# A change to a kernel

A Trainium2 kernel in raw Bass for eight cores. Each change is traced through the code before it is run; then its result is given, and at the end why.

## The inputs

From the reference program:

~~~python
kernel_name = 'mk_recurrent_d1_jaxref_4096_84cf19'
def setup_inputs(seed: int = 0):
    np.random.seed(seed)
    _w = jnp.asarray
    def _L0_attn_setup():
        import math
        import jax, jax.numpy as jnp
        import numpy as np
        NUM_HEADS = 32
        HIDDEN = 4096
        HEAD_DIM = HIDDEN // NUM_HEADS
        NEG_INF = -1e+30
        def _alibi_slopes(n: int) -> jnp.ndarray:
            cp2 = 2 ** math.floor(math.log2(n))
            base = 2.0 ** (-2.0 ** (-(math.log2(cp2) - 3)))
            slopes = base ** np.arange(1, cp2 + 1, dtype=np.float64)
            if cp2 != n:
                extra_base = 2.0 ** (-2.0 ** (-(math.log2(2 * cp2) - 3)))
                rem = min(cp2, n - cp2)
                extra = extra_base ** np.arange(1, 1 + 2 * rem, 2, dtype=np.float64)
                slopes = np.concatenate([slopes, extra])
            return jnp.asarray(slopes, dtype=jnp.float32)
        key = jax.random.key(seed)
        k1, k2, k3 = jax.random.split(key, 3)
        B, S = (2, 2048)
        hidden_states = jax.random.normal(k1, (B, S, HIDDEN), dtype=jnp.float32)
        Wqkv = jax.random.normal(k2, (HIDDEN, NUM_HEADS * HEAD_DIM + 2 * HEAD_DIM), dtype=jnp.float32) * 0.02
        Wo = jax.random.normal(k3, (HIDDEN, HIDDEN), dtype=jnp.float32) * 0.02
        return {'hidden_states': hidden_states, 'Wqkv': Wqkv, 'Wo': Wo}
    _L0_attn_in = _L0_attn_setup()
    def _L0_ffn_setup():
        import jax, jax.numpy as jnp
        import numpy as np
        HIDDEN = 4096
        INTER = 11008
        SPARSITY = 0.5
        def _ternary_weight(key, out_dim, in_dim, sparsity):
            k_mask, k_sign = jax.random.split(key)
            nonzero = jax.random.bernoulli(k_mask, 1.0 - sparsity, (out_dim, in_dim))
            sign = jnp.where(jax.random.bernoulli(k_sign, 0.5, (out_dim, in_dim)), 1.0, -1.0)
            return (nonzero * sign).astype(jnp.float32)
        key = jax.random.key(seed)
        kx, kg, ku, kd, ksg, ksu, ksd = jax.random.split(key, 7)
        x = jax.random.normal(kx, (4, 2048, HIDDEN), dtype=jnp.float32)
        Wg = _ternary_weight(kg, INTER, HIDDEN, SPARSITY)
        Wu = _ternary_weight(ku, INTER, HIDDEN, SPARSITY)
        Wd = _ternary_weight(kd, HIDDEN, INTER, SPARSITY)
        ag = jax.random.uniform(ksg, (INTER,), dtype=jnp.float32, minval=0.5, maxval=1.5) / np.sqrt(HIDDEN)
        au = jax.random.uniform(ksu, (INTER,), dtype=jnp.float32, minval=0.5, maxval=1.5) / np.sqrt(HIDDEN)
        ad = jax.random.uniform(ksd, (HIDDEN,), dtype=jnp.float32, minval=0.5, maxval=1.5) / np.sqrt(INTER)
        return {'x': x, 'Wg': Wg, 'Wu': Wu, 'Wd': Wd, 'ag': ag, 'au': au, 'ad': ad}
    _L0_ffn_in = _L0_ffn_setup()
    _d = {
        "L0_attn_hidden_states": _L0_attn_in["hidden_states"],
        "L0_attn_Wqkv": _L0_attn_in["Wqkv"],
        "L0_attn_Wo": _L0_attn_in["Wo"],
        "L0_ffn_Wg": _L0_ffn_in["Wg"],
        "L0_ffn_Wu": _L0_ffn_in["Wu"],
        "L0_ffn_Wd": _L0_ffn_in["Wd"],
        "L0_ffn_ag": _L0_ffn_in["ag"],
        "L0_ffn_au": _L0_ffn_in["au"],
        "L0_ffn_ad": _L0_ffn_in["ad"],
    }
    _x0 = _d["L0_attn_hidden_states"]
    _d["L0_attn_hidden_states"] = jax.random.normal(jax.random.fold_in(jax.random.key(seed), 1), (2, 4096, 4096), dtype=_x0.dtype)
    del _x0
    return _d
~~~

## The kernel

This version passes the check below. Parts that the changes do not touch are left out, as marked.

~~~python
import math
from contextlib import ExitStack
import numpy as np
import concourse.bass as bass
import concourse.mybir as mybir
from concourse.bass_utils import run_bass_kernel_spmd
F32 = mybir.dt.float32
BF16 = mybir.dt.bfloat16
AF = mybir.ActivationFunctionType
ALU = mybir.AluOpType
AX = mybir.AxisListType
B, S, HID, NH, DH, INTER = 2, 4096, 4096, 32, 128, 11008
HC = HID // 128
IC = INTER // 128
NBLK = S // 128
OWN = 32
TQ = NBLK * OWN
OTH = 128 - OWN
SCALE = 1.0 / math.sqrt(DH)
EPS = 1e-5
NEG = -1e30
NU = 2 * NH
SLOTS = 32
BOFF = 6
WOFF = BOFF + 4
RING = 4
TAIL = 5
FIRST = 12
LNM = 14
def _alibi_slopes(n=NH):
    cp2 = 2 ** math.floor(math.log2(n))
    base = 2.0 ** (-(2.0 ** (-(math.log2(cp2) - 3))))
    slopes = base ** np.arange(1, cp2 + 1, dtype=np.float64)
    if cp2 != n:
        extra_base = 2.0 ** (-(2.0 ** (-(math.log2(2 * cp2) - 3))))
        rem = min(cp2, n - cp2)
        extra = extra_base ** np.arange(1, 1 + 2 * rem, 2, dtype=np.float64)
        slopes = np.concatenate([slopes, extra])
    return slopes.astype(np.float64)
SLOPES = _alibi_slopes()
NCH = (16, 32)
def width(half, c):
    return 512 - 32 * (c - 16 * half) if c >= 16 * half else 512
UOFF = ([], [])
UTOT = []
# ... lines 46 to 51 left out
def cum(n):
    return 48 * (n // 2) + 16 * (n % 2)
def rcum(n):
    return 12 * (n // 2) + 4 * (n % 2)
def slot_chunk(n, t):
    if n < 0 or n >= NU:
        return None
    if n % 2 == 1:
        return t
    return t // 2 if t % 2 == 0 else None
M = {}
_c = 16512
def _put(name, nbytes):
    global _c
    M[name] = _c
    _c = (_c + nbytes + 31) // 32 * 32
# ... lines 68 to 89 left out
M["xtile"] = 101760
# ... lines 91 to 106 left out
WDP = ((0, 22), (22, 44), (44, 65), (65, 86))
HLOADS = [("hA", 0, 10), ("hA", 10, 20), ("hA", 20, 30), ("hA", 30, 40),
          ("hB", 40, 49), ("hB", 49, 58),
          ("hC", 58, 67), ("hC", 67, 76), ("hC", 76, 86)]
S_BK = (4, 5)
PV_BK, RS_BK = 6, 7
def main_items():
    ffn = [(kind, ic) for ic in range(IC) for kind in ("g", "u")]
    items, done = ffn[:FIRST] + [("q", 0)], FIRST
    start = 32 * (FIRST + 1)
    total = 32 * (len(ffn) + NH - TAIL) - start
    for h in range(1, NH):
        at = start + int(total * (2 * h - 0.7) / (NU + 1.3))
        upto = (at // 32 - 1 - h) // 2 * 2
        items += ffn[done:upto] + [("q", h)]
        done = upto
    return items + ffn[done:]
ITEMS = main_items()
NPAIR = 32 * len(ITEMS)
def other_runs(x):
    runs, o = [], 256 * x
    while o < 256 * (x + 1):
        blk, r = o // OTH, o % OTH
        n = min(OTH - r, 256 * (x + 1) - o)
        whole = (256 * (x + 1) - o) // OTH
        if r == 0 and whole > 1:
            runs.append((o - 256 * x, whole * OTH, blk, 0, whole))
            o += whole * OTH
        else:
            runs.append((o - 256 * x, n, blk, r, 1))
            o += n
    return runs
def x_buf(i):
    return i % 3 if i < 8 else i % 2
def x_turn(i):
    return sum(x_buf(j) == x_buf(i) for j in range(i + 1))
def x_after(i):
    return next((j for j in range(i + 1, 32) if x_buf(j) == x_buf(i)), None)
def s_banks(sched):
    uses = [ev for ev in sched if ev[0] in ("a", "top", "spr", "cmb")]
    return uses, {use: k for k, use in enumerate(uses)}
def schedule():
    ev = []
    pos, released, pending = 0, 0, []
    def main(upto):
        nonlocal pos
        if upto > pos:
            ev.append(("m", pos, upto))
            pos = upto
    def release():
        nonlocal released
        if pending:
            ev.append(("gate", pending.pop()))
        while released < pos // 32:
            if ITEMS[released][0] == "u" and pending:
                ev.append(("gate", pending.pop()))
            ev.append(("rel", released))
            if ITEMS[released][0] == "g":
                pending.append(released)
            released += 1
    def turn(i, pairs, last):
        for g in range(8):
            if g == 7 and i + 1 < 32:
                ev.append(("ln", i + 1))
            ev.append(("tr", i, g))
            release()
            main(pos + (pairs if g < 7 else last))
    ev.append(("ln", 0))
    for i in range(8):
        ev.append(("nm", i))
        if i >= 4:
            ev.append(("mh", (i - 4) // 2, 0, 16 * (i % 2), 16 * (i % 2) + 16))
        turn(i, 0, 0)
        if i in (3, 7):
            ev.append(("kv", i // 4))
    ev.append(("mh", 0, 1, 0, 32))
    ev.append(("mh", 1, 1, 0, 32))
    pos = 64
    for i in range(8, 32):
        ev.append(("nm", i))
        turn(i, 1, LNM - 7)
        if i % 2 == 1:
            ev.append(("kv", 2 + (i - 8) // 2))
    for q in range(8):
        ev.append(("vt", q))
        main(pos + 1)
    main(32 * (FIRST + 1))
    release()
    last = 32 * (NU + 1) + WOFF + 5
    plan, cost, cols = [], [], []
    for g in range(last):
        p, t = g // 32, g % 32
        head, mid, tail, w, pe = [], [], [], 350, 0
        wn, wc = (g - WOFF) // 32 - 1, slot_chunk((g - WOFF) // 32 - 1, (g - WOFF) % 32)
        if t == WOFF % 32 and 1 <= p - 1 <= NU:
            head += [("pvc", p - 2), ("rh", p - 2)]
        c = slot_chunk(p, t)
        if c is not None:
            head.append(("a", p, c))
            w += 350 + int(1.04 * width(p % 2, c))
            pe += width(p % 2, c)
        if g >= 1:
            c0 = slot_chunk((g - 1) // 32, (g - 1) % 32)
            if c0 is not None:
                mid.append(("g", (g - 1) // 32, c0))
        if t == 0 and p % 2 == 0 and p // 2 + 1 < NH and p < NU:
            mid.append(("hb", p // 2 + 1))
        if t == 3 and 1 <= p <= NU:
            mid.append(("mx", p - 1))
            w += 1300
        if t == WOFF + 1 and 1 <= p - 1 <= NU:
            mid.append(("rl", p - 2))
            w += 700
        if t == WOFF + 4 and 1 <= p - 1 <= NU:
            mid.append(("nrm", p - 2))
            w += 4200
        bn, bc = (g - BOFF) // 32 - 1, slot_chunk((g - BOFF) // 32 - 1, (g - BOFF) % 32)
        if bc is not None:
            mid.append(("b", bn, bc))
            w += 160 + int(1.04 * width(bn % 2, bc))
# ... lines 227 to 250 left out
    for (before, behind), w, pe in zip(plan, cost, cols):
# ... lines 252 to 264 left out
def build_nc():
    nc = bass.Bass("TRN2", target_bir_lowering=False)
    def din(name, shape):
        return nc.dram_tensor(name, shape, F32, kind="ExternalInput").ap()
# ... lines 269 to 272 left out
    wkv4 = din("wkv4", [2, 128, HC, 128])
# ... lines 274 to 283 left out
    outT = nc.dram_tensor("outT", [HC, 128, TQ], F32, kind="ExternalOutput").ap()
    h_d = nc.dram_tensor("h_d", [IC, 128, TQ], BF16, kind="Internal").ap()
    at_d = nc.dram_tensor("at_d", [NH, 128, TQ], BF16, kind="Internal").ap()
    s_d = nc.dram_tensor("s_d", [HC, 128, TQ], F32, kind="Internal").ap()
    def sb(name, shape, dt, at=None, off=0):
        return nc.alloc_sbuf_tensor_at(name, shape, dt, offset=M[at or name] + off).ap()
    ones_bf = sb("ones_bf", [128, 128], BF16)
# ... lines 291 to 299 left out
    mv = sb("mv", [128, 2, 2], F32)
    varp = sb("varp", [128, 2, 1], F32)
    lcol = sb("lcol", [128, 2, 1], F32)
    rstd = sb("rstd", [128, 2, 1], F32)
# ... lines 304 to 306 left out
    xn = sb("xn", [128, HC, TQ], BF16)
# ... lines 308 to 320 left out
    i32 = sb("i32", [128, 128], BF16)
    wring = sb("wring", [128, RING, HC, 128], BF16)
    sgs = sb("sgs", [128, 2, 512], F32)
    hst = sb("hst", [128, 2, TQ], BF16)
    xtile = [sb(f"xtile{i}", [128, HID], F32, at="xtile", off=i * 16384) for i in (0, 1)]
    xtile.append(sb("xtile2", [128, HID], F32, at="xcv"))
    xntok = sb("xntok", [128, HID], BF16)
    vT = sb("vT", [128, S], BF16)
    wkv = sb("wkv", [128, 2, HC, 128], BF16)
    xcv = sb("xcv", [128, HC, 256], BF16)
    atT = sb("atT", [128, NH, TQ], BF16)
    wo = sb("wo", [128, 2, HC, 128], BF16)
# ... lines 333 to 338 left out
    sE = sb("sE", [128, 2, 512], F32)
    xE = sb("xE", [128, 2, 512], F32)
    def hview(ic, half):
        reg = "hA" if ic < 40 else "hB" if ic < 58 else "hC"
        t, o = hreg[reg]
        return t[:, ic - o, 512 * half:512 * half + 512]
    ktv = ktsb.rearrange("d (j r) -> d j r", r=128)
    vTv = vT.rearrange("d (j r) -> d j r", r=128)
    P = nc.alloc_psum_tensor("P", [128, 8, 512], F32).ap()
    est = ExitStack()
    SM = {}
    names = ["c0", "c1", "c2", "c3", "c4", "c5", "c6", "c7", "ones",
             "x0", "x1", "x2", "bs", "mvs", "stat", "ln", "rstd", "xn", "trp", "trev", "wkv", "kv",
             "kve", "vtp", "vte",
             "qt", "skp", "s", "u", "mk", "ac", "acc", "tm", "mxr", "mh", "mx",
             "mbp", "mbe", "w", "p", "pv", "rs", "pvc", "rh", "rl", "rt", "cbe", "rz", "at", "atd",
             "w0", "w1", "w2", "w3", "fm", "sil", "gg", "cs", "h", "hd0", "hd1",
             "atl", "wo0", "wo1", "om", "oa", "ob", "sd0", "sd1",
             "wd0", "wd1", "wd2", "wd3", "ea", "dm", "gE", "gs", "o", "sl0", "sl1",
             "xl0", "xl1", "out0", "out1"]
    names += [f"hl{j}" for j in range(len(HLOADS))]
    for s_ in names:
        SM[s_] = est.enter_context(nc.semaphore("s_" + s_))
    sched = schedule()
    s_uses, s_turn = s_banks(sched)
    def s_bank(*use):
        return P[:, S_BK[s_turn[use] % 2], :]
    with nc.Block() as block:
        @block.sync
        def _(q):
# ... lines 369 to 372 left out
            def x_load(i):
                src = (x_own[i * 128:(i + 1) * 128, :] if i < 8
                       else x_oth[(i - 8) * 128:(i - 7) * 128, :])
                q.dma_start(xtile[x_buf(i)][:], src).then_inc(SM[f"x{x_buf(i)}"], 16)
            def at_store(m):
                q.wait_ge(SM["at"], m + 1)
                q.dma_start(at_d[m // 2, :, 512 * (m % 2):512 * (m % 2) + 512], at[:]
                            ).then_inc(SM["atd"], 16)
                if m == NU - 1:
                    q.wait_ge(SM["atd"], 16 * NU)
                    q.wait_ge(SM["pv"], cum(NU))
                    q.wait_ge(SM["rs"], rcum(NU))
                    for j in range(8):
                        q.dma_start(atT[:, 4 * j:4 * j + 4, :],
                                    at_d[4 * j:4 * j + 4, :, :].rearrange("h d t -> d h t")
                                    ).then_inc(SM["atl"], 16)
            def h_store(ic):
                q.wait_ge(SM["h"], ic + 1)
                q.dma_start(h_d[ic, :, :], hst[:, ic % 2, :]).then_inc(SM[f"hd{ic % 2}"], 16)
            x_load(0)
            x_load(1)
            x_load(2)
            for ev in sched:
                if ev[0] == "nm" and x_after(ev[1]) is not None:
                    q.wait_ge(SM["xn"], ev[1] + 1)
                    x_load(x_after(ev[1]))
                elif ev[0] == "nrm":
                    at_store(ev[1])
                elif ev[0] == "rel" and ITEMS[ev[1]][0] == "u":
                    h_store(ITEMS[ev[1]][1])
            q.wait_ge(SM["hd0"], 16 * 43)
            q.wait_ge(SM["hd1"], 16 * 43)
            q.wait_ge(SM["fm"], len(ITEMS))
            for j, (reg, lo, hi) in enumerate(HLOADS[:6]):
                t, o = hreg[reg]
                q.dma_start(t[:, lo - o:hi - o, :],
                            h_d[lo:hi, :, :].rearrange("c p t -> p c t")
                            ).then_inc(SM[f"hl{j}"], 16)
            for oc in range(HC):
                q.wait_ge(SM["oa"], oc + 1)
                q.wait_ge(SM["ob"], oc + 1)
                q.dma_start(s_d[oc, :, :], sst[:, oc % 2, :]).then_inc(SM[f"sd{oc % 2}"], 16)
            for j, (reg, lo, hi) in enumerate(HLOADS):
                if j >= 6:
                    t, o = hreg[reg]
                    q.dma_start(t[:, lo - o:hi - o, :],
                                h_d[lo:hi, :, :].rearrange("c p t -> p c t")
                                ).then_inc(SM[f"hl{j}"], 16)
            q.wait_ge(SM["sd0"], 16 * 16)
# ... lines 422 to 431 left out
                                ).then_inc(SM[f"sl{half}"], 16)
                    if e >= 2:
                        q.wait_ge(SM[f"out{half}"], 16 * oc)
                    q.dma_start(xE[:, half, :], x_ownT[oc, :, 512 * half:512 * half + 512]
                                ).then_inc(SM[f"xl{half}"], 16)
            q.wait_ge(SM["out0"], 16 * HC)
            q.wait_ge(SM["out1"], 16 * HC)
        @block.gpsimd
        def _(g):
            g.dma_start(I_bf[:], ident[:, :]).then_inc(SM["c6"], 16)
            g.wait_ge(SM["x1"], 16)
            for f in range(2):
                g.dma_start(wkv[:, f, :, :], wkv4[f, :, :, :]).then_inc(SM["wkv"], 16)
            for k, (kind, idx) in enumerate(ITEMS):
                if k == 0:
                    g.wait_ge(SM["x0"], 32)
                elif k == 2:
                    g.wait_ge(SM["x0"], 48)
                elif k >= RING:
                    g.wait_ge(SM["fm"], k - RING + 1)
                src = {"q": wq4, "g": wg4, "u": wu4}[kind][idx, :, :, :]
                g.dma_start(wring[:, k % RING, :, :], src).then_inc(SM[f"w{k % RING}"], 16)
            g.wait_ge(SM["at"], NU)
            for oc in range(HC):
                if oc >= 2:
                    g.wait_ge(SM["om"], oc - 1)
                g.dma_start(wo[:, oc % 2, :, :], wo4[oc, :, :, :]
                            ).then_inc(SM[f"wo{oc % 2}"], 16)
            g.wait_ge(SM["om"], HC)
            for oc in range(HC):
                for pc, (lo, hi) in enumerate(WDP):
                    if oc >= 1:
                        g.wait_ge(SM["dm"], 4 * (oc - 1) + pc + 1)
                    g.dma_start(wd[:, pc, 0:hi - lo, :], wd4[oc, :, lo:hi, :]
                                ).then_inc(SM[f"wd{pc}"], 16)
        @block.tensor
        def _(t):
            t.wait_ge(SM["c6"], 16)
            t.wait_ge(SM["c0"], 16)
            t.wait_ge(SM["ones"], 3)
            def tr(i, g):
                k = 8 * i + g
                t.wait_ge(SM["xn"], i + 1)
                if k >= 2:
                    t.wait_ge(SM["trev"], k - 1)
                for c in range(4):
                    cc = 4 * g + c
                    ins = t.matmul(P[:, S_BK[k % 2], c * 128:(c + 1) * 128],
                                   xntok[:, cc * 128:(cc + 1) * 128], I_bf[:],
                                   start=True, stop=True)
                ins.then_inc(SM["trp"], 1)
            def kv(x):
                t.wait_ge(SM["wkv"], 32)
                t.wait_ge(SM["trev"], 32 * (x + 1) if x < 2 else 64 + 16 * (x - 1))
                if x >= 1:
                    t.wait_ge(SM["kve"], 2 * x)
                for f in range(2):
                    for cc in range(HC):
                        if x < 2:
                            out = P[:, (PV_BK, RS_BK)[f], :]
                            rhs = xn[:, cc, 512 * x:512 * x + 512]
                        else:
                            out = P[:, (PV_BK, RS_BK)[f], 0:256]
                            rhs = xcv[:, cc, :]
                        ins = t.matmul(out, wkv[:, f, cc, :], rhs,
                                       start=(cc == 0), stop=(cc == HC - 1))
                    ins.then_inc(SM["kv"], 1)
            def vt(q):
                t.wait_ge(SM["kve"], 28)
                if q >= 2:
                    t.wait_ge(SM["vte"], q - 1)
                else:
                    t.wait_ge(SM["trev"], 256)
                for c in range(4):
                    j = 4 * q + c
                    ins = t.matmul(P[:, S_BK[q % 2], c * 128:(c + 1) * 128],
                                   vT[:, j * 128:(j + 1) * 128], I_bf[:], start=True, stop=True)
                ins.then_inc(SM["vtp"], 1)
            def main_half(k, half, lo, hi):
                if lo == 0:
                    t.wait_ge(SM[f"w{k % RING}"], 16)
                    t.wait_ge(SM["trev"], 32 * (half + 1))
                for cc in range(lo, hi):
                    ins = t.matmul(P[:, 2 * k + half, :], wring[:, k, cc, :],
                                   xn[:, cc, 512 * half:512 * half + 512],
                                   start=(cc == 0), stop=(cc == HC - 1))
                if half == 1 and hi == HC:
                    ins.then_inc(SM["fm"], 1)
            def main(lo, hi):
                for p in range(lo, hi):
                    k, cc = p // 32, p % 32
                    st = 2 * (k % 2)
                    if cc == 0:
                        t.wait_ge(SM[f"w{k % RING}"], 16 * (k // RING + 1))
                        if k >= 2:
                            kind, idx = ITEMS[k - 2]
                            t.wait_ge(SM[{"q": "qt", "g": "gg", "u": "h"}[kind]], idx + 1)
                    for half in range(2):
                        ins = t.matmul(P[:, st + half, :], wring[:, k % RING, cc, :],
                                       xn[:, cc, 512 * half:512 * half + 512],
                                       start=(cc == 0), stop=(cc == HC - 1))
                    if cc == HC - 1:
                        ins.then_inc(SM["fm"], 1)
            def take_bank(*use):
                k = s_turn[use]
                if k >= 2:
# ... lines 538 to 542 left out
                    elif prev[0] == "spr":
                        t.wait_ge(SM["mbe"], prev[1] + 1)
                    else:
                        t.wait_ge(SM["cbe"], prev[1] + 1)
                return s_bank(*use)
            def score(n, c):
                h, half = n // 2, n % 2
                N = width(half, c)
                if c == 0:
                    t.wait_ge(SM["qt"], h + 1)
                    if n == 0:
                        t.wait_ge(SM["vte"], 8)
                bank = take_bank("a", n, c)
                t.matmul(bank[:, 0:N], ktsb[:, c * 128:(c + 1) * 128],
                         qt[:, h % 2, 512 * half + 512 - N:512 * half + 512],
                         start=True, stop=True).then_inc(SM["s"], 1)
            def weigh(n, c):
                half = n % 2
                N = width(half, c)
                first, last_c = c == 0, c == NCH[half] - 1
                t.wait_ge(SM["p"], cum(n) + c + 1)
                if first and n >= 1:
                    t.wait_ge(SM["pvc"], n)
                pr = pb[half][:, 2 * UOFF[half][c]:2 * UOFF[half][c] + N]
                t.matmul(P[:, PV_BK, 512 - N:512], vk[:, c, :], pr, start=first, stop=last_c
                         ).then_inc(SM["pv"], 1)
            def row_sums(n, r):
# ... lines 570 to 572 left out
                work = [(c, c % 4, r == 0 and (half == 1 or c == 0), ones_bf[:, 0:32])
                        for c in range(4 * r, 4 * r + 4)]
                if half == 0 and r == 0:
                    work[1:1] = [(0, g, True, zz[:]) for g in (1, 2, 3)]
                for c, g, first, wts in work:
                    N = width(half, c)
                    o = 2 * UOFF[half][c]
                    ins = t.matmul(P[32 * g:32 * g + 32, RS_BK, 512 - N:512], wts,
                                   pb[half][:, o:o + N], start=first, stop=(c >= NCH[half] - 4))
                ins.then_inc(SM["rs"], 1)
            def combine(n):
                t.wait_ge(SM["rl"], n + 1)
                bank = take_bank("cmb", n)
                t.matmul(bank, i32[:], at[:], start=True, stop=False)
                t.matmul(bank, i32[:], rlo[:], start=False, stop=True).then_inc(SM["rt"], 1)
            def top(n):
                t.wait_ge(SM["acc"], n + 1)
                bank = take_bank("top", n)
                for b in range(4):
                    ins = t.transpose(bank[:, b * 128:(b + 1) * 128],
                                      acc[:, n % 2, b * 128:(b + 1) * 128], idf[:])
                ins.then_inc(SM["tm"], 1)
            def spread(n):
                t.wait_ge(SM["mx"], n + 1)
                bank = take_bank("spr", n)
                for b in range(4):
                    o = bank[:, b * 128:(b + 1) * 128]
                    t.matmul(o, mhi[:, b:b + 1].to_broadcast([128, 128]), I_bf[:],
                             start=True, stop=False)
                    ins = t.matmul(o, mlo[:, b:b + 1].to_broadcast([128, 128]), I_bf[:],
                                   start=False, stop=True)
                ins.then_inc(SM["mbp"], 1)
            for ev in sched:
                if ev[0] == "tr":
                    tr(ev[1], ev[2])
                elif ev[0] == "kv":
                    kv(ev[1])
                elif ev[0] == "vt":
                    vt(ev[1])
                elif ev[0] == "mh":
                    main_half(*ev[1:])
                elif ev[0] == "m":
                    main(ev[1], ev[2])
                elif ev[0] == "a":
                    score(ev[1], ev[2])
                elif ev[0] == "top":
                    top(ev[1])
                elif ev[0] == "spr":
                    spread(ev[1])
                elif ev[0] == "cmb":
                    combine(ev[1])
                elif ev[0] == "w":
                    weigh(ev[1], ev[2])
# ... lines 626 to 630 left out
            for oc in range(HC):
                t.wait_ge(SM[f"wo{oc % 2}"], 16 * (oc // 2 + 1))
                if oc >= 4:
                    t.wait_ge(SM["oa"], oc - 3)
                    t.wait_ge(SM["ob"], oc - 3)
                for cc in range(NH):
                    for half in range(2):
                        ins = t.matmul(P[:, (2 * oc + half) % 8, :], wo[:, oc % 2, cc, :],
                                       atT[:, cc, 512 * half:512 * half + 512],
                                       start=(cc == 0), stop=(cc == NH - 1))
                ins.then_inc(SM["om"], 1)
            t.wait_ge(SM["oa"], HC)
            t.wait_ge(SM["ob"], HC)
            first_ic = {lo: j for j, (_, lo, _) in enumerate(HLOADS)}
            for oc in range(HC):
                if oc >= 4:
                    t.wait_ge(SM["gE"], 2 * oc - 6)
                for pc, (lo, hi) in enumerate(WDP):
                    t.wait_ge(SM[f"wd{pc}"], 16 * (oc + 1))
                    for ic in range(lo, hi):
                        if oc == 0 and ic in first_ic:
                            t.wait_ge(SM[f"hl{first_ic[ic]}"], 16)
                        for half in range(2):
                            ins = t.matmul(P[:, 2 * (oc % 4) + half, :], wd[:, pc, ic - lo, :],
                                           hview(ic, half), start=(ic == 0), stop=(ic == IC - 1))
                            if ic == IC - 1 and half == 0:
                                ins.then_inc(SM["ea"], 1)
                    ins.then_inc(SM["dm"], 1)
        @block.vector
        def _(v):
# ... lines 661 to 666 left out
            nac = [0]
            def ln(i):
                v.wait_ge(SM[f"x{x_buf(i)}"], 16 * x_turn(i))
                for j in range(8):
                    ins = v.bn_stats(bst[:, i % 2, j * 6:(j + 1) * 6],
                                     xtile[x_buf(i)][:, j * 512:(j + 1) * 512])
                ins.then_inc(SM["bs"], 1)
                v.wait_ge(SM["bs"], i + 1)
                v.bn_aggr(mv[:, i % 2, :], bst[:, i % 2, :]).then_inc(SM["mvs"], 1)
                v.wait_ge(SM["mvs"], i + 1)
                v.tensor_scalar_add(varp[:, i % 2, :], mv[:, i % 2, 1:2], EPS
                                    ).then_inc(SM["stat"], 1)
            def nm(i):
                v.wait_ge(SM["rstd"], i + 1)
                if i >= 1:
                    v.wait_ge(SM["trp"], 8 * i)
                v.tensor_scalar(xntok[:], xtile[x_buf(i)][:], mv[:, i % 2, 0:1],
                                rstd[:, i % 2, 0:1], ALU.subtract, ALU.mult
                                ).then_inc(SM["xn"], 1)
            def head_bias(h):
                v.tensor_scalar(skp[:, h % 2, :], kpos[:], float(SLOPES[h]), None, ALU.mult
                                ).then_inc(SM["skp"], 1)
            def shift(n, c):
                half = n % 2
                N = width(half, c)
                o = UOFF[half][c]
                if c == 0:
                    v.wait_ge(SM["mbe"], n + 1)
                    v.wait_ge(SM["ac"], cum(n + 1))
                v.tensor_tensor(ub[half][:, o:o + N], ub[half][:, o:o + N],
                                mb[:, n % 2, 512 - N:512], ALU.subtract).then_inc(SM["w"], 1)
            def masked(n, c):
                o = UOFF[n % 2][c]
                v.wait_ge(SM["u"], cum(n) + c + 1)
                v.tensor_tensor(ub[n % 2][:, o:o + OWN], ub[n % 2][:, o:o + OWN], mask[:],
                                ALU.add).then_inc(SM["mk"], 1)
            def greatest(n, c):
                half = n % 2
                N = width(half, c)
# ... lines 706 to 710 left out
                if c == 0:
                    if n >= 2:
                        v.wait_ge(SM["tm"], n - 1)
                    ins = v.tensor_copy(acc[:, n % 2, :], ub[half][:, o:o + N])
                else:
                    v.wait_ge(SM["ac"], nac[0])
                    ins = v.tensor_tensor(acc[:, n % 2, 512 - N:512],
                                          acc[:, n % 2, 512 - N:512], ub[half][:, o:o + N],
                                          ALU.max)
                ins.then_inc(SM["ac"], 1)
                nac[0] += 1
                if c == NCH[half] - 1:
                    v.wait_ge(SM["ac"], nac[0])
                    v.nop().then_inc(SM["acc"], 1)
            def top(n):
                v.wait_ge(SM["tm"], n + 1)
                if n >= 1:
                    v.wait_ge(SM["mbp"], n)
                v.tensor_reduce(mx[:], s_bank("top", n).rearrange("p (b k) -> p b k", k=128),
                                AX.X, ALU.max).then_inc(SM["mxr"], 1)
                v.wait_ge(SM["mxr"], n + 1)
                v.tensor_copy(mhi[:], mx[:]).then_inc(SM["mh"], 1)
                v.wait_ge(SM["mh"], n + 1)
                v.tensor_tensor(mlo[:], mx[:], mhi[:], ALU.subtract).then_inc(SM["mx"], 1)
            def sums_low(m):
                v.wait_ge(SM["rh"], m + 1)
                v.tensor_tensor(rlo[:], P[:, RS_BK, :], at[:], ALU.subtract
                                ).then_inc(SM["rl"], 1)
            def norm(m):
                v.wait_ge(SM["cbe"], m + 1)
                v.reciprocal(rz[:], rz[:]).then_inc(SM["rz"], 1)
                v.wait_ge(SM["rz"], m + 1)
                v.wait_ge(SM["pvc"], m + 1)
                v.tensor_tensor(at[:], pvs[:], rz[:], ALU.mult).then_inc(SM["at"], 1)
            def gate(k, ic):
                st = 2 * (k % 2)
                v.wait_ge(SM["sil"], ic + 1)
                v.scalar_tensor_tensor(sgs[:, :, :], sgs[:, :, :], 1.0, P[:, st:st + 2, :],
                                       ALU.add, ALU.mult).then_inc(SM["gg"], 1)
            def ffn(k, ic):
                st = 2 * (k % 2)
                v.wait_ge(SM["fm"], k + 1)
                v.wait_ge(SM["gg"], ic + 1)
                if ic >= 2:
                    v.wait_ge(SM[f"hd{ic % 2}"], 16 * (ic // 2))
                v.scalar_tensor_tensor(hst[:, ic % 2, :].rearrange("p (b k) -> p b k", k=512),
                                       P[:, st:st + 2, :], au_t[:, ic:ic + 1],
                                       sgs[:, :, :], ALU.mult, ALU.mult
                                       ).then_inc(SM["h"], 1)
            v.wait_ge(SM["c1"], 16)
            v.wait_ge(SM["c2"], 16)
            v.tensor_scalar(ag_t[:], ag_t[:], 0.5, None, ALU.mult).then_inc(SM["cs"], 1)
            v.wait_ge(SM["cs"], 1)
            v.tensor_tensor(au_t[:], au_t[:], ag_t[:], ALU.mult).then_inc(SM["cs"], 1)
            v.wait_ge(SM["cs"], 2)
            head_bias(0)
            for ev in sched:
                if ev[0] == "ln":
                    ln(ev[1])
                elif ev[0] == "nm":
                    nm(ev[1])
                elif ev[0] == "k":
                    masked(ev[1], ev[2])
                elif ev[0] == "g":
                    greatest(ev[1], ev[2])
                elif ev[0] == "hb":
                    head_bias(ev[1])
                elif ev[0] == "b":
                    shift(ev[1], ev[2])
                elif ev[0] == "mx":
                    top(ev[1])
                elif ev[0] == "rl":
                    sums_low(ev[1])
                elif ev[0] == "nrm":
                    norm(ev[1])
                elif ev[0] == "gate":
                    gate(ev[1], ITEMS[ev[1]][1])
                elif ev[0] == "rel" and ITEMS[ev[1]][0] == "u":
                    ffn(ev[1], ITEMS[ev[1]][1])
            for oc in range(HC):
# ... lines 791 to 802 left out
                v.wait_ge(SM[f"xl{half}"], 16 * (oc + 1))
                v.tensor_tensor(xE[:, half, :], xE[:, half, :], sE[:, half, :], ALU.add
                                ).then_inc(SM["o"], 1)
        @block.scalar
        def _(s):
            s.wait_ge(SM["cs"], 2)
            s.wait_ge(SM["c3"], 16)
            def ln(i):
                s.wait_ge(SM["stat"], i + 1)
                s.activation(lcol[:, i % 2, :], varp[:, i % 2, :], AF.Ln).then_inc(SM["ln"], 1)
                s.wait_ge(SM["ln"], i + 1)
                if i >= 2:
                    s.wait_ge(SM["xn"], i - 1)
                s.activation(rstd[:, i % 2, :], lcol[:, i % 2, :], AF.Exp, scale=-0.5
                             ).then_inc(SM["rstd"], 1)
            def tr(i, g):
                k = 8 * i + g
                s.wait_ge(SM["trp"], k + 1)
                if i < 8:
                    dst = xn[:, 4 * g:4 * g + 4, i * 128:(i + 1) * 128]
                else:
                    x = (i - 8) // 2
                    if x >= 1 and i % 2 == 0 and g == 0:
                        s.wait_ge(SM["kv"], 2 * (x + 2))
                    dst = xcv[:, 4 * g:4 * g + 4, 128 * (i % 2):128 * (i % 2) + 128]
                s.activation(dst, P[:, S_BK[k % 2], :].rearrange("p (c t) -> p c t", t=128),
                             AF.Copy).then_inc(SM["trev"], 1)
            def kv(x):
                for f, dst in ((0, ktv), (1, vTv)):
                    s.wait_ge(SM["kv"], 2 * x + f + 1)
                    bk = (PV_BK, RS_BK)[f]
                    if x < 2:
                        d = dst[:, 16 * x:16 * x + 16, 0:OWN]
                        src = P[:, bk, :].rearrange("d (j r) -> d j r", r=OWN)
                        ins = s.activation(d, src, AF.Copy)
                    else:
                        for first, n, blk, r, nb in other_runs(x - 2):
                            d = dst[:, blk:blk + nb, OWN + r:OWN + r + n // nb]
                            src = P[:, bk, first:first + n].rearrange("d (j r) -> d j r", j=nb)
                            ins = s.activation(d, src, AF.Copy)
                    ins.then_inc(SM["kve"], 1)
            def vt(q):
                s.wait_ge(SM["vtp"], q + 1)
                s.activation(vk[:, 4 * q:4 * q + 4, :],
                             P[:, S_BK[q % 2], :].rearrange("p (c d) -> p c d", d=128),
                             AF.Copy).then_inc(SM["vte"], 1)
            def qt_out(k, h):
                s.wait_ge(SM["fm"], k + 1)
                if h >= 2:
                    s.wait_ge(SM["s"], 48 * (h - 1))
                s.activation(qt[:, h % 2, :].rearrange("p (b k) -> p b k", k=512),
                             P[:, 2 * (k % 2):2 * (k % 2) + 2, :], AF.Copy,
                             scale=SCALE).then_inc(SM["qt"], 1)
            def biased(n, c):
                h, half = n // 2, n % 2
                N = width(half, c)
                o = UOFF[half][c]
                s.wait_ge(SM["s"], cum(n) + c + 1)
                if c == 0:
                    s.wait_ge(SM["skp"], h + 1)
                if n >= 2:
                    s.wait_ge(SM["pv"], cum(n - 2) + c + 1)
                    s.wait_ge(SM["rs"], rcum(n - 2) + c // 4 + 1)
                s.activation(ub[half][:, o:o + N], s_bank("a", n, c)[:, 0:N], AF.Identity,
                             bias=skp[:, h % 2, c:c + 1]).then_inc(SM["u"], 1)
            def expo(n, c):
                half = n % 2
                N = width(half, c)
                o = UOFF[half][c]
                s.wait_ge(SM["w"], cum(n) + c + 1)
                s.activation(pb[half][:, 2 * o:2 * o + N], ub[half][:, o:o + N], AF.Exp
                             ).then_inc(SM["p"], 1)
            def weighed(m):
                s.wait_ge(SM["pv"], cum(m + 1))
                if m >= 1:
                    s.wait_ge(SM["at"], m)
                s.activation(pvs[:], P[:, PV_BK, :], AF.Copy).then_inc(SM["pvc"], 1)
            def sums_high(m):
                s.wait_ge(SM["rs"], rcum(m + 1))
                if m >= 1:
                    s.wait_ge(SM["atd"], 16 * m)
                s.activation(at[:], P[:, RS_BK, :], AF.Copy).then_inc(SM["rh"], 1)
            def sums_out(m):
                s.wait_ge(SM["rt"], m + 1)
                s.activation(rz[:], s_bank("cmb", m), AF.Copy).then_inc(SM["cbe"], 1)
            def spread(n):
                s.wait_ge(SM["mbp"], n + 1)
                s.activation(mb[:, n % 2, :], s_bank("spr", n), AF.Copy).then_inc(SM["mbe"], 1)
            def ffn(k, ic):
                st = 2 * (k % 2)
                s.wait_ge(SM["fm"], k + 1)
                if ic >= 1:
                    s.wait_ge(SM["h"], ic)
                s.activation(sgs[:, :, :], P[:, st:st + 2, :], AF.Tanh,
                             scale=ag_t[:, ic:ic + 1]).then_inc(SM["sil"], 1)
            for ev in sched:
                if ev[0] == "ln":
                    ln(ev[1])
                elif ev[0] == "tr":
                    tr(ev[1], ev[2])
                elif ev[0] == "kv":
                    kv(ev[1])
                elif ev[0] == "vt":
                    vt(ev[1])
                elif ev[0] == "a":
                    biased(ev[1], ev[2])
                elif ev[0] == "b":
                    expo(ev[1], ev[2])
                elif ev[0] == "pvc":
# ... lines 912 to 916 left out
                elif ev[0] == "spr":
                    spread(ev[1])
                elif ev[0] == "rel" and ITEMS[ev[1]][0] == "q":
                    qt_out(ev[1], ITEMS[ev[1]][1])
                elif ev[0] == "rel" and ITEMS[ev[1]][0] == "g":
                    ffn(ev[1], ITEMS[ev[1]][1])
            for oc in range(HC):
# ... lines 924 to 928 left out
            for e in range(2 * HC):
                oc, half = e // 2, e % 2
                if half == 0:
                    s.wait_ge(SM["ea"], oc + 1)
                else:
                    s.wait_ge(SM["dm"], 4 * oc + 4)
                if e >= 1:
# ... lines 936 to 943 left out
def _rows(c):
    b, p = c // 4, c % 4
    blk = 128 * np.arange(NBLK)[:, None]
    own = blk + OWN * p + np.arange(OWN)[None, :]
    rest = np.concatenate([np.arange(OWN * p), np.arange(OWN * (p + 1), 128)])
    return b, own.reshape(-1), (blk + rest[None, :]).reshape(-1)
# ... lines 950 to 956 left out
    def lay(a):
        return np.ascontiguousarray(a)
# ... lines 959 to 985 left out
def _unstage(c, oT):
    b, own, _ = _rows(c)
    return oT.reshape(HID, TQ).T, b, own
def kernel(**inputs):
    in_maps = _stage(inputs)
    nc = build_nc()
    res = run_bass_kernel_spmd(nc, in_maps, core_ids=list(range(8)))
    y = np.empty((B, S, HID), np.float32)
    for c in range(8):
        rows, b, own = _unstage(c, res.results[c]["outT"])
        y[b, own] = rows
    return y
~~~

## The check

Each version is built for the chip and then run in the instruction-level simulator with its race detector on. The run must end, and the outputs must be finite and agree with the reference within bounds. A version can fail by a data race, a semaphore race, a deadlock, NaN or inf, wrong values, a read of memory that it has not written, or a refusal by the build. The simulator fills memory that was never written with NaN and refuses most reads of bytes that still belong to an earlier tile. The race detector takes semaphore waits and drains, with what follows from them, as order. Queue order serves between TensorE's matmuls and transposes, except in the row-tile case below; on another engine it does not order a compute instruction's write after an earlier compute instruction's read, whatever the distance. It also counts as data races, when nothing orders them, two engines on one PSUM bank and 32-partition quadrant, reads included; two matmuls from different row tiles of one tiling mode into one bank and quadrant; and two Pool instructions in which different Q7 cores both read or both write the same 16 partitions, the cores being counted from each operand's start partition. A wait on an engine's compute instruction covers its earlier compute instructions. Most reads of SBUF or PSUM bytes last written under another tensor's name are refused, padding included.

## Change 1, to the kernel above

~~~diff
--- before.py
+++ after.py
@@ -25,8 +25,8 @@
 WOFF = BOFF + 4
 RING = 4
 TAIL = 5
-FIRST = 12
-LNM = 14
+FIRST = 14
+LNM = 20
 def _alibi_slopes(n=NH):
     cp2 = 2 ** math.floor(math.log2(n))
     base = 2.0 ** (-(2.0 ** (-(math.log2(cp2) - 3))))
@@ -164,29 +164,39 @@
             if ITEMS[released][0] == "g":
                 pending.append(released)
             released += 1
-    def turn(i, pairs, last):
+    def turn(i, behind):
+        ev.append(("nm", i, 0))
+        ev.append(("nm", i, 1))
+        if i + 1 < 32:
+            ev.append(("ln", i + 1))
         for g in range(8):
-            if g == 7 and i + 1 < 32:
-                ev.append(("ln", i + 1))
+            if i >= 8 and g == 4 and i + 1 < 32:
+                ev.append(("dev", i + 1))
             ev.append(("tr", i, g))
             release()
-            main(pos + (pairs if g < 7 else last))
+            behind(g)
+        if i < 8:
+            ev.append(("dev", i + 1))
+    def keys_values(x, first, per):
+        def behind(g):
+            for j in range(first + g * per, first + (g + 1) * per, 4):
+                ev.append(("kvp", x, j // 32, j % 32, j % 32 + 4))
+            if first + (g + 1) * per == 64:
+                ev.append(("kv", x))
+        return behind
+    def pairs(g):
+        main(pos + (2 if g < 7 else LNM - 14))
     ev.append(("ln", 0))
+    ev.append(("dev", 0))
     for i in range(8):
-        ev.append(("nm", i))
-        if i >= 4:
-            ev.append(("mh", (i - 4) // 2, 0, 16 * (i % 2), 16 * (i % 2) + 16))
-        turn(i, 0, 0)
-        if i in (3, 7):
-            ev.append(("kv", i // 4))
-    ev.append(("mh", 0, 1, 0, 32))
-    ev.append(("mh", 1, 1, 0, 32))
-    pos = 64
+        turn(i, keys_values(0, 32 * (i - 5), 4) if i in (5, 6) else lambda g: None)
     for i in range(8, 32):
-        ev.append(("nm", i))
-        turn(i, 1, LNM - 7)
+        turn(i, keys_values(1, 0, 8) if i == 8 else pairs)
         if i % 2 == 1:
-            ev.append(("kv", 2 + (i - 8) // 2))
+            x = 2 + (i - 8) // 2
+            ev.append(("kvp", x, 0, 0, 32))
+            ev.append(("kvp", x, 1, 0, 32))
+            ev.append(("kv", x))
     for q in range(8):
         ev.append(("vt", q))
         main(pos + 1)
@@ -348,7 +358,7 @@
     est = ExitStack()
     SM = {}
     names = ["c0", "c1", "c2", "c3", "c4", "c5", "c6", "c7", "ones",
-             "x0", "x1", "x2", "bs", "mvs", "stat", "ln", "rstd", "xn", "trp", "trev", "wkv", "kv",
+             "x0", "x1", "x2", "bs", "mvs", "stat", "ln", "rstd", "xn", "trp", "trev", "wkv0", "wkv1", "kv",
              "kve", "vtp", "vte",
              "qt", "skp", "s", "u", "mk", "ac", "acc", "tm", "mxr", "mh", "mx",
              "mbp", "mbe", "w", "p", "pv", "rs", "pvc", "rh", "rl", "rt", "cbe", "rz", "at", "atd",
@@ -393,8 +403,8 @@
             x_load(1)
             x_load(2)
             for ev in sched:
-                if ev[0] == "nm" and x_after(ev[1]) is not None:
-                    q.wait_ge(SM["xn"], ev[1] + 1)
+                if ev[0] == "nm" and ev[2] == 1 and x_after(ev[1]) is not None:
+                    q.wait_ge(SM["xn"], 2 * ev[1] + 2)
                     x_load(x_after(ev[1]))
                 elif ev[0] == "nrm":
                     at_store(ev[1])
@@ -441,13 +451,11 @@
             g.dma_start(I_bf[:], ident[:, :]).then_inc(SM["c6"], 16)
             g.wait_ge(SM["x1"], 16)
             for f in range(2):
-                g.dma_start(wkv[:, f, :, :], wkv4[f, :, :, :]).then_inc(SM["wkv"], 16)
+                g.dma_start(wkv[:, f, :, :], wkv4[f, :, :, :]).then_inc(SM[f"wkv{f}"], 16)
             for k, (kind, idx) in enumerate(ITEMS):
-                if k == 0:
-                    g.wait_ge(SM["x0"], 32)
-                elif k == 2:
-                    g.wait_ge(SM["x0"], 48)
-                elif k >= RING:
+                if k < RING:
+                    g.wait_ge(SM[f"x{k % 2}"], 48 + 16 * (k // 2))
+                else:
                     g.wait_ge(SM["fm"], k - RING + 1)
                 src = {"q": wq4, "g": wg4, "u": wu4}[kind][idx, :, :, :]
                 g.dma_start(wring[:, k % RING, :, :], src).then_inc(SM[f"w{k % RING}"], 16)
@@ -471,7 +479,7 @@
             t.wait_ge(SM["ones"], 3)
             def tr(i, g):
                 k = 8 * i + g
-                t.wait_ge(SM["xn"], i + 1)
+                t.wait_ge(SM["xn"], 2 * i + 1 + g // 4)
                 if k >= 2:
                     t.wait_ge(SM["trev"], k - 1)
                 for c in range(4):
@@ -480,21 +488,22 @@
                                    xntok[:, cc * 128:(cc + 1) * 128], I_bf[:],
                                    start=True, stop=True)
                 ins.then_inc(SM["trp"], 1)
-            def kv(x):
-                t.wait_ge(SM["wkv"], 32)
-                t.wait_ge(SM["trev"], 32 * (x + 1) if x < 2 else 64 + 16 * (x - 1))
-                if x >= 1:
-                    t.wait_ge(SM["kve"], 2 * x)
-                for f in range(2):
-                    for cc in range(HC):
-                        if x < 2:
-                            out = P[:, (PV_BK, RS_BK)[f], :]
-                            rhs = xn[:, cc, 512 * x:512 * x + 512]
-                        else:
-                            out = P[:, (PV_BK, RS_BK)[f], 0:256]
-                            rhs = xcv[:, cc, :]
-                        ins = t.matmul(out, wkv[:, f, cc, :], rhs,
-                                       start=(cc == 0), stop=(cc == HC - 1))
+            def kv(x, f, lo, hi):
+                if lo == 0:
+                    t.wait_ge(SM[f"wkv{f}"], 16)
+                    t.wait_ge(SM["trev"], 32 * (x + 1) if x < 2 else 64 + 16 * (x - 1))
+                    if x >= 1:
+                        t.wait_ge(SM["kve"], 2 * x - 1 + f)
+                for cc in range(lo, hi):
+                    if x < 2:
+                        out = P[:, (PV_BK, RS_BK)[f], :]
+                        rhs = xn[:, cc, 512 * x:512 * x + 512]
+                    else:
+                        out = P[:, (PV_BK, RS_BK)[f], 0:256]
+                        rhs = xcv[:, cc, :]
+                    ins = t.matmul(out, wkv[:, f, cc, :], rhs,
+                                   start=(cc == 0), stop=(cc == HC - 1))
+                if hi == HC:
                     ins.then_inc(SM["kv"], 1)
             def vt(q):
                 t.wait_ge(SM["kve"], 28)
@@ -507,20 +516,12 @@
                     ins = t.matmul(P[:, S_BK[q % 2], c * 128:(c + 1) * 128],
                                    vT[:, j * 128:(j + 1) * 128], I_bf[:], start=True, stop=True)
                 ins.then_inc(SM["vtp"], 1)
-            def main_half(k, half, lo, hi):
-                if lo == 0:
-                    t.wait_ge(SM[f"w{k % RING}"], 16)
-                    t.wait_ge(SM["trev"], 32 * (half + 1))
-                for cc in range(lo, hi):
-                    ins = t.matmul(P[:, 2 * k + half, :], wring[:, k, cc, :],
-                                   xn[:, cc, 512 * half:512 * half + 512],
-                                   start=(cc == 0), stop=(cc == HC - 1))
-                if half == 1 and hi == HC:
-                    ins.then_inc(SM["fm"], 1)
             def main(lo, hi):
                 for p in range(lo, hi):
                     k, cc = p // 32, p % 32
                     st = 2 * (k % 2)
+                    if p == 0:
+                        t.wait_ge(SM["trev"], 64)
                     if cc == 0:
                         t.wait_ge(SM[f"w{k % RING}"], 16 * (k // RING + 1))
                         if k >= 2:
@@ -605,12 +606,10 @@
             for ev in sched:
                 if ev[0] == "tr":
                     tr(ev[1], ev[2])
-                elif ev[0] == "kv":
-                    kv(ev[1])
+                elif ev[0] == "kvp":
+                    kv(*ev[1:])
                 elif ev[0] == "vt":
                     vt(ev[1])
-                elif ev[0] == "mh":
-                    main_half(*ev[1:])
                 elif ev[0] == "m":
                     main(ev[1], ev[2])
                 elif ev[0] == "a":
@@ -676,11 +675,12 @@
                 v.wait_ge(SM["mvs"], i + 1)
                 v.tensor_scalar_add(varp[:, i % 2, :], mv[:, i % 2, 1:2], EPS
                                     ).then_inc(SM["stat"], 1)
-            def nm(i):
+            def nm(i, p):
                 v.wait_ge(SM["rstd"], i + 1)
                 if i >= 1:
-                    v.wait_ge(SM["trp"], 8 * i)
-                v.tensor_scalar(xntok[:], xtile[x_buf(i)][:], mv[:, i % 2, 0:1],
+                    v.wait_ge(SM["trp"], 8 * i - 4 + 4 * p)
+                v.tensor_scalar(xntok[:, 2048 * p:2048 * p + 2048],
+                                xtile[x_buf(i)][:, 2048 * p:2048 * p + 2048], mv[:, i % 2, 0:1],
                                 rstd[:, i % 2, 0:1], ALU.subtract, ALU.mult
                                 ).then_inc(SM["xn"], 1)
             def head_bias(h):
@@ -768,7 +768,7 @@
                 if ev[0] == "ln":
                     ln(ev[1])
                 elif ev[0] == "nm":
-                    nm(ev[1])
+                    nm(ev[1], ev[2])
                 elif ev[0] == "k":
                     masked(ev[1], ev[2])
                 elif ev[0] == "g":
@@ -812,7 +812,7 @@
                 s.activation(lcol[:, i % 2, :], varp[:, i % 2, :], AF.Ln).then_inc(SM["ln"], 1)
                 s.wait_ge(SM["ln"], i + 1)
                 if i >= 2:
-                    s.wait_ge(SM["xn"], i - 1)
+                    s.wait_ge(SM["xn"], 2 * i - 2)
                 s.activation(rstd[:, i % 2, :], lcol[:, i % 2, :], AF.Exp, scale=-0.5
                              ).then_inc(SM["rstd"], 1)
             def tr(i, g):
@@ -896,7 +896,7 @@
                 s.activation(sgs[:, :, :], P[:, st:st + 2, :], AF.Tanh,
                              scale=ag_t[:, ic:ic + 1]).then_inc(SM["sil"], 1)
             for ev in sched:
-                if ev[0] == "ln":
+                if ev[0] == "dev":
                     ln(ev[1])
                 elif ev[0] == "tr":
                     tr(ev[1], ev[2])
~~~

### Trace

1. Hunks, in order.
- `FIRST` 12→14, `LNM` 14→20: item list and pacing.
- `turn`, `keys_values`, `pairs`: event order; new events `("nm", i, p)`, `"dev"`, `"kvp"`; `"mh"` and `pos = 64` removed.
- Names: `wkv` becomes `wkv0`, `wkv1`.
- Sync: x loads wait `xn >= 2*i + 2`.
- gpsimd: `wkv{f}` increments; first four `wring` loads wait x0 or x1 at 48, then 64.
- PE: `tr` waits on half tiles; `kv(x, f, lo, hi)` in pieces on banks 6 and 7; `main_half` gone; `trev >= 64` at p = 0.
- Vector: `nm(i, p)` writes half of `xntok`. Scalar: `ln` driven by `dev`, with `xn >= 2*i - 2`.

2. Item arithmetic. `main_items` starts with 14 gate/up items and q0, so `start` = 480. `total` = 32·(172+32−5) − 480 = 5888. For h = 1, `at` = 480 + 117 = 597, 597//32 = 18, `upto` = 16. For h = 31, `at` = 480 + 5527 = 6007, 187 − 1 − 31 = 155, `upto` = 154. All `upto` are even, so every g is directly followed by its u.

3. Event counts. `pairs` gives 7·2 + 6 = 20 pairs per tile, from i = 9 to 31: 23·20 = 460. The eight `vt` steps bring 468, and `main(32 * (FIRST + 1))` ends at 480. `pos` starts at 0, so no pair is skipped now that `pos = 64` is gone. The plan then starts at 480. Its pacing lies in the left-out part of `schedule`, which is not guessed at; `q_h` ends at or before `at`, about 0.7 of a 32-step unit ahead of score n = 2h, as the printed formula intends.

4. Does each tile get one `dev`? `dev 0` is explicit; i = 0..7 append 1..8; i = 8..30 append 9..31 at g = 4. Each follows the vector `ln` of the same tile, which `turn` emits before the group loop. No duplicates and no gap.

5. `xntok` halves. Groups 0..3 read columns 0..2047, groups 4..7 the rest. `nm(i, 0)` waits `trp >= 8*i - 4`: for i = 1, four groups of tile 0; for i = 31, 244, which is tile 30's group 3. `nm(i, 1)` waits 8i. PE waits `2 * i + 1 + g // 4`: tile 0 needs 1, then 2; tile 31 needs 63, then 64. Both directions are ordered.

6. Statistics buffers, since `ln(i+1)` moved forward. It rewrites `mv[(i+1)%2]`, which both `nm(i-1, *)` read; Vector queue order alone would not order that write. `nm(i, 1)` just ahead waited `trp >= 8*i`, and `tr(i-1, 7)` waited `xn >= 2i`, so both reads are over. `bst` of tile i−1 was released by its own `mvs` wait. `varp` of tile i−1 was read before `rstd` reached i, which `nm(i-1)` waited for. On Scalar, `rstd[i%2]` is rewritten after `xn >= 2*i - 2`, exactly both halves of tile i−2. `lcol` follows the same chain through `stat`.

7. x loads. Buffer 0 holds 0, 3, 6, 8, 10…; buffer 1 holds 1, 4, 7, 9…. A reload after `xn >= 2*i + 2` covers both normalising reads, and the earlier `bn_stats` reads on that engine. `ln(i+1)` needs a load issued at some earlier `nm(·, 1)`: tile 8 after `nm(6)`, tile 9 after `nm(7)`, tile 31 after `nm(29)`. `xtile2` shares bytes with `xcv`; its last tile is 5, and `tr(8, 0)` on Scalar waits `trp >= 65`, far behind the reads of tile 5. All 32 chunks of `xcv` are written before a `kvp` reads them (trev 80 for x = 2).

8. gpsimd waits. k = 0: x0 48 (tile 6); k = 1: x1 48 (tile 7); k = 2: x0 64 (tile 8); k = 3: x1 64 (tile 9). Can this hang? Tile 9's load needs `nm(7, 1)` only, and PE first needs `w0` in turn 9. From k = 4 the wait is `fm >= k - RING + 1`, which is 1 at k = 4. Loads on one x semaphore follow one another through the reuse wait, so 48 and 64 each have a single set of completions. The loads now begin later than before, and no printed line makes a late start unsafe.

9. Key/value pieces. i = 5 gives f = 0, chunks 0-4 to 28-32; i = 6 gives f = 1, then `("kv", 0)`. i = 8 with `per` 8 gives two pieces per group, f = 0 in groups 0..3, f = 1 in 4..7, then `("kv", 1)`. Odd i from 9 add x = 2..13. `lo == 0` carries the waits; `hi == HC` the increment, twice per x. Reuse: `kve >= 2 * x - 1 + f`; x = 1 needs 1 for bank 6 and 2 for bank 7; x = 13 needs 25 and 26. These match the Scalar increments, and the last value, 28, meets `vt`. The bits cleared by `start` cover one bank, as the Trainium skill's page "PSUM — Partial Sum Buffer" states, so transposes into banks 4 and 5 between pieces do not disturb the sums. `xcv` reuse at i = 10 waits kv 6, which is x = 0, 1, 2 complete.

10. Waits that went with `main_half`: w0/w1 at 16 are taken by `main` at cc = 0, and trev 32 and 64 by the new `p == 0` wait on 64. Its `fm` increment is replaced by `main`'s at cc = 31.

11. Deadlock through `gg`. Item 0 ends at pair 32; the following `release` emits `rel 0`, the next the gate. Steps are at most 6 pairs, so the gate comes well before pair 64, where k = 2 waits. Near the end, the release at 454 has already released item 13; k = 14 starts at 448 and needs gate 12, emitted soon after pair 416. q0 is released at 480, before score 0. Sync's `h_store` waits lie in the same event order, so x loads behind them still progress.

12. Scalar at g = 4 of i ≥ 8 waits `stat` before it evicts group 4. That value comes from Vector's `ln(i+1)`, queued ahead of all releases of turn i. Vector needs only tile i−1's transposes for it, so there is no cycle with PE's `trev` wait.

13. Weighing. No fault was found. The riskiest new access is the half-tile overwrite of `xntok` together with the earlier `ln(i+1)`, closed by `v.wait_ge(SM["trp"], 8 * i - 4 + 4 * p)`. The residual risk is the hidden pacing under the new `FIRST`. The forecast is a pass.

Verdict before the run: it passes the check (chance of passing: 88 in 100).

### Result

The version passed the check. It also gave the right result on a Trainium2 chip.

## Why change 1 passed

A near version failed with a semaphore race:

~~~text
SemaphoreRace: PE (I-1886) waits for semaphore $120 s_wkv >= 16, which can be met by Pool (I-911) (incremented it to 16) and also by Pool (I-912) (incremented it to 32): on hardware the wait may pass after either.
~~~

From that version to this one:

~~~diff
--- before.py
+++ after.py
@@ -359,5 +359,5 @@
     SM = {}
     names = ["c0", "c1", "c2", "c3", "c4", "c5", "c6", "c7", "ones",
-             "x0", "x1", "x2", "bs", "mvs", "stat", "ln", "rstd", "xn", "trp", "trev", "wkv", "kv",
+             "x0", "x1", "x2", "bs", "mvs", "stat", "ln", "rstd", "xn", "trp", "trev", "wkv0", "wkv1", "kv",
              "kve", "vtp", "vte",
              "qt", "skp", "s", "u", "mk", "ac", "acc", "tm", "mxr", "mh", "mx",
@@ -452,5 +452,5 @@
             g.wait_ge(SM["x1"], 16)
             for f in range(2):
-                g.dma_start(wkv[:, f, :, :], wkv4[f, :, :, :]).then_inc(SM["wkv"], 16)
+                g.dma_start(wkv[:, f, :, :], wkv4[f, :, :, :]).then_inc(SM[f"wkv{f}"], 16)
             for k, (kind, idx) in enumerate(ITEMS):
                 if k < RING:
@@ -491,5 +491,5 @@
             def kv(x, f, lo, hi):
                 if lo == 0:
-                    t.wait_ge(SM["wkv"], 16 * (f + 1))
+                    t.wait_ge(SM[f"wkv{f}"], 16)
                     t.wait_ge(SM["trev"], 32 * (x + 1) if x < 2 else 64 + 16 * (x - 1))
                     if x >= 1:
~~~

The place most easily broken is the weight wait. Before the change `kv` ran both f in one call behind `t.wait_ge(SM["wkv"], 32)`, the full total of two DMAs. The pieces let f = 0 start before the second half is loaded, so a partial count becomes tempting.

The near version took it: `t.wait_ge(SM["wkv"], 16 * (f + 1))`, with both DMAs adding to `s_wkv`. The message names PE I-1886 waiting for 16, met by Pool I-911 (to 16) or I-912 (to 32). Nothing orders the two DMAs.

The deciding rule comes from the message and from the Trainium skill's page "DMA: Bandwidth & Descriptors": two DMAs in flight on one semaphore can let a wait for the first alone pass before the first has landed, so each needs its own unless the second is ordered after the first or after that wait. Here `.then_inc(SM[f"wkv{f}"], 16)` and `t.wait_ge(SM[f"wkv{f}"], 16)` leave one DMA per semaphore, and 16 means that half has landed.

The other partial counts hold: the x loads on one semaphore are chained, since each reload waits `xn >= 2 * ev[1] + 2` after the tile before it was read. The `xntok` halves hold by `8 * i - 4 + 4 * p` against `2 * i + 1 + g // 4`.

The trace in hindsight. The forecast was right. Steps 5 to 9 carried it, with the half-tile and x-load counts recounted correctly. Step 9 says only that "`lo == 0` carries the waits" and never tests `wkv{f}` against the increments of the two loads, the place where the near version broke.

Step 12 is false at "Vector needs only tile i−1's transposes": `ln` also waits for `x{x_buf(i)}`, and the `nm` calls ahead wait for `rstd >= i + 1`, which Scalar supplied one turn earlier. No cycle follows. Step 11's "Steps are at most 6 pairs" holds only inside the turns: `main(32 * (FIRST + 1))` goes from 468 to 480 in one step, and no release lies between 454 and 480; the items needed there were already released, as the step goes on to say.

Step 3 and step 13 leave the pacing in the left-out part of `schedule` open; the pass settles it for this build.

To carry over. When a wait for the total of several DMAs is split into waits for parts, check that each part has its own semaphore or that each DMA a wait does not count is ordered after the DMAs it counts or after the wait; without such an order, a partial count on a shared semaphore does not say which DMA landed.
